# A change to a kernel

A Trainium2 kernel in raw Bass. Each change is traced through the code before it is run; then its result is given, and at the end why.

## The inputs

From the reference program:

~~~python
kernel_name = 'mk_xattn_ffn_d1_seqx_r8_51f745'
~~~

The reference program's inputs, by name, type and shape:

~~~text
x: float32 [8, 128, 512]
ctx_4096: float32 [8, 128, 512]
L0_xattn_Wq: float32 [512, 4096]
L0_xattn_bq: float32 [4096]
L0_xattn_Wkv: float32 [512, 2048]
L0_xattn_bkv: float32 [2048]
L0_xattn_Wo: float32 [4096, 512]
L0_xattn_bo: float32 [512]
L0_ffn_W_base: float32 [512, 512]
L0_ffn_b_base: float32 [512]
L0_ffn_lora_A: float32 [16, 8, 512]
L0_ffn_lora_B: float32 [16, 512, 8]
L0_ffn_router_W: float32 [16, 512]
L0_ffn_router_b: float32 [16]
L0_ffn_domain_prior: float32 [16]
L0_ffn_active: int32 [4]
~~~

## The kernel

This version passes the check below. Parts that the changes do not touch are left out, as marked.

~~~python
from contextlib import ExitStack
import concourse.bass as bass
from concourse import mybir
F32 = mybir.dt.float32
F32R = mybir.dt.float32r
I32 = mybir.dt.int32
ALU = mybir.AluOpType
ACT = mybir.ActivationFunctionType
AX_X = mybir.AxisListType.X
P = 128
B = 8
HID = 512
C = HID // P
G = 8
H = 4
UNITS = G * B
HALF = B // 2 * P
E_TOT, E_ACT, RANK = 16, 4, 8
ER, JR = E_TOT * RANK, E_ACT * RANK
STACK = 3 * JR
BIAS_ROWS = slice(STACK, STACK + 2)
SCALE = float(P) ** -0.5
EPS = 1e-5
# ... lines 24 to 39 stand in the diff
NEXT_ORDER = [("a", 1), ("a", 2), ("b", 1), ("b", 2), ("a", 6), ("b", 6), ("a", 7), ("b", 7),
# ... lines 41 to 44 left out
ORDER = [FIRST_ORDER] + [NEXT_ORDER] * (G - 1)
# ... lines 46 to 50 left out
RING = 7
BLK = P // 4
VALUE_SLOTS = {-4: 0} | {B * g + 4: g + 1 for g in range(G - 1)}
BO_SLOTS = [1, 2, 3, 4, 5, 6, 9, 10]
PAIR = {"a": 0, "b": 1}
SUM_X = (1, 6, 7, 4)
# ... lines 57 to 59 left out
SUM_BLOCK = {5: 0, 6: 1, 7: 2, 3: 3}
# ... lines 61 to 67 left out
def build(nc, x, ctx_t, wq, wk, wv, wo, bq, bk, bv, bo, w_base, b_base, lora_a, lora_b,
          router_w, router_b, prior, active, out):
    stack = ExitStack()
    with stack:
        def sb(name, shape, dt=F32, within=stack):
            return within.enter_context(nc.sbuf_tensor(name, shape, dt))
        def ps(name, shape):
# ... lines 75 to 80 stand in the diff
        wq_hi = sb("wq_hi", [P, RING, 2, P], F32R)
        wq_lo = sb("wq_lo", [P, RING, 2, P], F32R)
        ident = sb("ident", [P, P])
        bias_q = sb("bias_q", [P, G * H])
        bias_k = sb("bias_k", [P, G])
# ... lines 86 to 114 left out
            ctx_raw = sb("ctx_raw", [P, B, C, P], within=early)
        raw_q = sb("raw_q", [P, H, C, P])
        sum_q = sb("sum_q", [P, 2, 4, 2, P])
        with ExitStack() as first:
            ctx_hi = sb("ctx_hi", [P, C, B * P], F32R, first)
            ctx_lo = sb("ctx_lo", [P, C, B * P], F32R, first)
            wk_hi = sb("wk_hi", [P, 2, C, P], F32R, first)
            wk_lo = sb("wk_lo", [P, 2, C, P], F32R, first)
            raw_k = sb("raw_k", [P, 2, C, P], within=first)
            kst = sb("kst", [P, 2, HALF], within=first)
# ... lines 125 to 135 stand in the diff
        ot_lo = sb("ot_lo", [P, 2, H * P], F32R)
        q_two_odd = sb("q_two_odd", [P, H, HALF])
# ... lines 138 to 172 left out
        v_kept = nc.dram_tensor("v_kept", (G, P, B, P), F32, kind="Internal").ap()
# ... lines 174 to 178 left out
        out_ps = ps("out_ps", [P, HID])
        qx_ps = ps("qx_ps", [P, 2, HALF])
# ... lines 181 to 194 stand in the diff
        out_stored = sem("out_stored")
# ... lines 196 to 210 stand in the diff
        sum_step, wq_hi_done, wq_lo_done = sem("sum_step"), sem("wq_hi_done"), sem("wq_lo_done")
        q_done, qx_stored, qy_stored = sem("q_done"), sem("qx_stored"), sem("qy_stored")
        scored, maxed, exped, inverted, normed = (sem(n) for n in (
# ... lines 214 to 222 left out
        x2t_stored, x2hi_stored, x2lo_stored = sem("x2t_stored"), sem("x2hi_stored"), sem("x2lo_stored")
        wb_hi_done, wb_lo_done = sem("wb_hi_done"), sem("wb_lo_done")
        lora_in_done, gate_step, gate_exped = sem("lora_in_done"), sem("gate_step"), sem("gate_exped")
# ... lines 226 to 236 stand in the diff
            return 16 * [k_buffer(m) for m in range(jobs)].count(i)
# ... lines 238 to 262 left out
        def za_ps(b):
            return qx_ps[0:STACK, 1, P:2 * P] if b < 4 else score_ps[0:STACK, 0, 0:P]
        def projects_first(u):
            return u <= LAST + 1 and len(slot_products(u)) < 2
        def by_head(raw):
# ... lines 268 to 274 stand in the diff
        LAST = UNITS - B
        BASE_PARTS = {LAST - 2: (0, 1), LAST - 1: (2, 3)}
        @block.sync
        def _(sp):
# ... lines 279 to 286 stand in the diff
                sp.dma_start(raw_k[:, g % 2, :, :], wk[g, :, :, :]).then_inc(rawk_in[g % 2], 16)
# ... lines 288 to 300 stand in the diff
            def load_q(g, h):
                if g:
                    sp.wait_ge(wq_lo_done, NQ * (g - 1) + 1 + ORDER[g - 1].index(("a" if h < 2 else "b", 4)))
                    sp.wait_ge(sum_step, 8 * (g - 1) + (4 if h < 2 else 8))
                sp.dma_start(raw_q[:, h, :, :], wq[H * g + h, :, :, :]).then_inc(rawq_in[h], 16)
            def load_o(g, h):
                if g:
                    sp.wait_ge(wo_lo_done, H * (g - 1) + h + 1)
# ... lines 309 to 321 stand in the diff
            def swap_x(i):
                sp.wait_ge(x_turned, 4 * i + 4)
                for a in range(H):
                    rows = slice(a * BLK, (a + 1) * BLK)
                    sp.dma_start(x_kept[i, :, a, :].rearrange("(c j) x -> j c x", c=H),
# ... lines 327 to 335 stand in the diff
                sp.wait_ge(turned, t + 1)
                for a in range(H):
                    rows = slice(a * BLK, (a + 1) * BLK)
                    sp.dma_start(kept[:, a, :].rearrange("(c j) x -> j c x", c=H),
                                 turned_32[rows, :, :, :].rearrange("j c h i -> j c (h i)")).then_inc(pt_out, 16)
                if t >= 2:
                    sp.wait_ge(ptlo_stored, t - 1)
                sp.wait_ge(pt_out, 16 * H * (t + 1))
# ... lines 344 to 399 stand in the diff
                    load_values(g + 1)
                if w == 1 and 0 <= g < G - 1:
# ... lines 402 to 421 left out
                if u == LAST - 4:
                    sp.wait_ge(wq_lo_done, NQ * G)
                    sp.dma_start(base_all[BIAS_ROWS, :], b_base.to_broadcast([2, HID])).then_inc(base_in, 16)
                    sp.dma_start(wb_raw, w_base.rearrange("c p n -> p c n")).then_inc(wb_in, 16)
# ... lines 426 to 432 stand in the diff
                    sp.dma_start(lb_raw, lora_b).then_inc(ffn_in, 16)
# ... lines 434 to 438 left out
        def _(pool):
# ... lines 440 to 447 left out
            def minus(dst, a, b):
                return nc.gpsimd.tensor_tensor(dst, a, b, ALU.subtract)
            def ctx_low(b):
                pool.wait_ge(ctx_hi_done, b + 1)
                cols = slice(b * P, (b + 1) * P)
                minus(ctx_lo[:, :, cols], ctx_raw[:, b, :, :], ctx_hi[:, :, cols].bitcast(F32)).then_inc(ctx_lo_late, 1)
# ... lines 454 to 462 stand in the diff
                pool.wait_ge(y_added, b + 1)
                nc.gpsimd.tensor_tensor(y[:, b, :], y[:, b, :], bo_all[:, :], ALU.add).then_inc(bo_added, 1)
            def power(first, count, seen):
                var = mean_rstd[:, first:first + count, 1]
                pool.wait_ge(eps_added, seen)
                nc.gpsimd.tensor_tensor(var, var, minus_half[:, 0:count], ALU.pow).then_inc(rstd_done, 1)
            def x_low(i):
                cols = slice(i * P, (i + 1) * P)
                pool.wait_ge(xhi_stored, 3 * i + 1)
                for k in range(2):
                    ins = minus(blocks_of(xn_lo[:, k, :, cols]), xt[2 * i][:, 2 * k:2 * k + 2, :, :],
                                blocks_of(xn_hi[:, k, :, cols].bitcast(F32)))
                ins.then_inc(xlo_stored, 1)
# ... lines 476 to 483 stand in the diff
                s = [sum_q[:, i, k, :, :] for k in range(4)]
# ... lines 485 to 495 left out
            def low_q(n):
                g, i = divmod(n, NQ)
                pair, prod = ORDER[g][i]
                pool.wait_ge(wq_hi_done, n + 1)
                if prod in RAW_BLOCK:
                    h, c = RAW_BLOCK[prod]
                    src = raw_q[:, 2 * PAIR[pair] + h, c:c + 2, :]
                else:
                    src = sum_q[:, PAIR[pair], SUM_BLOCK[prod], :, :]
                minus(wq_lo[:, n % RING, :, :], src, wq_hi[:, n % RING, :, :].bitcast(F32)).then_inc(wq_lo_done, 1)
            def low_o(g, h):
# ... lines 507 to 534 stand in the diff
                pool.wait_ge(x2hi_stored, b + 1)
                minus(x2_lo[b % 2], x2_t, x2_hi[b % 2].bitcast(F32)).then_inc(x2lo_stored, 1)
# ... lines 537 to 573 left out
        def _(act):
            def copy(dst, src):
                return nc.scalar.activation(dst, src, ACT.Copy)
# ... lines 577 to 604 stand in the diff
                    act.wait_ge(attended, B * (g - 1))
                copy(v_hi[g % 2][:, :, :], v_lo[g % 2][:, :, :].bitcast(F32)).then_inc(v_hi_done, 1)
# ... lines 607 to 612 stand in the diff
                copy(blocks_of(xn_hi[:, 2, :, cols]), xt[2 * i + 1][:, 2:4, :, :]).then_inc(xhi_stored, 1)
            def split_sums(i):
                act.wait_ge(xt_summed, 4 * i + 4)
                copy(xn_hi[:, 3:7, :, i * P:(i + 1) * P], xt_sum[:, :, :, :]).then_inc(xhi_stored, 1)
            def high_q(n):
# ... lines 618 to 661 left out
            def store_pt(t):
# ... lines 663 to 665 left out
                copy(heads(pt_hi[:, :]), by_head(pt_raw[:, t % 2, :, :, :])).then_inc(pthi_stored, 1)
            def store_ot(t):
                act.wait_ge(attended, t + 1)
# ... lines 669 to 714 stand in the diff
# ... lines 715 to 717 left out
                src = qx_ps[:, 0, :].rearrange("p (c n) -> p c n", c=C)
# ... lines 719 to 731 left out
            for u in ALL_SLOTS:
# ... lines 733 to 754 left out
                for g_, i in slot_products(u):
# ... lines 756 to 762 stand in the diff
                    act.wait_ge(az_done, 2)
                    copy(az[:, :, :], qx_ps[:, 1, 0:C * (JR + E_ACT)].rearrange("p (c n) -> p c n", c=C)).then_inc(az_stored, 1)
# ... lines 765 to 786 left out
# ... lines 787 to 793 stand in the diff
# ... lines 794 to 821 left out
            def minus(dst, a, b):
                return nc.vector.tensor_tensor(dst, a, b, ALU.subtract)
            def ctx_low(b):
# ... lines 825 to 833 stand in the diff
                for i in range(count):
                    dve.wait_ge(stats_done, seen + i + 1)
                    nc.vector.bn_aggr(mean_rstd[:, first + i, :], stats[:, first + i, :]).then_inc(aggr_done, 1)
# ... lines 837 to 852 left out
            def first_norm(j):
                if j:
                    dve.wait_ge(x_turned, j)
                row_norm(norm_x, j, ROWS[j], j // 2 + 1)
                dve.wait_ge(rows_normed, j + 1)
                if j >= 4:
                    dve.wait_ge(x_out, 16 * H)
                nc.vector.transpose(x_32[:, :, j % 4, :, :].rearrange("p c k i -> p k c i"),
                                    norm_x.rearrange("p (k c j) -> p k c j", k=C, c=C)).then_inc(x_turned, 1)
            def x_sums(i):
                one, two = xt[2 * i:2 * i + 2]
# ... lines 864 to 876 stand in the diff
# ... lines 877 to 906 left out
            def store_qy(g, i):
# ... lines 908 to 915 left out
                if prod == 2 and g:
                    dve.wait_ge(scored, B * (g - 1) + 4)
# ... lines 918 to 939 stand in the diff
            def gate_logits(b):
                dve.wait_ge(lora_in_done, b + 1)
                nc.vector.tensor_tensor(gates[:, 0, :], qx_ps[:, 1, JR:JR + E_ACT], gate_bias[:, :],
# ... lines 943 to 1024 left out
        def _(pe):
            def three(dst, terms, start=True, stop=True, onto=False):
                n = len(terms)
                for i, (s_hi, s_lo, m_hi, m_lo) in enumerate(terms):
                    nc.tensor.matmul(dst, s_hi, m_hi, start=start and i == 0, stop=False, skip_group_check=onto)
# ... lines 1030 to 1056 stand in the diff
                ins.then_inc(rows_turned, 1)
            def product(g, i):
                pair, prod = ORDER[g][i]
# ... lines 1060 to 1096 left out
            def project(u):
# ... lines 1098 to 1101 left out
                for h in range(H):
# ... lines 1103 to 1106 left out
                    for i, (s, m) in enumerate(((ot_hi, hi), (ot_hi, lo), (ot_lo, hi))):
                        ins = nc.tensor.matmul(out_ps[:, :], s[:, par, cols], m,
                                               start=(h == 0 and i == 0), stop=(h == H - 1 and i == 2))
                    ins.then_inc(projected, 1)
# ... lines 1111 to 1125 stand in the diff
                if b:
# ... lines 1127 to 1181 left out
            for u in ALL_SLOTS:
# ... lines 1183 to 1190 left out
                if mix is not None:
# ... lines 1192 to 1195 left out
                    if u >= UNITS:
# ... lines 1197 to 1204 stand in the diff
# ... lines 1205 to 1224 left out
    def by_head(w, width):
        return w.reshape(C, P, -1, width).transpose(2, 1, 0, 3)
# ... lines 1227 to 1256 left out
~~~

## The check

Each version is built for the chip and then run in the instruction-level simulator with its race detector on. The run must end, and the outputs must be finite and agree with the reference within bounds. A version can fail by a data race, a semaphore race, a deadlock, NaN or inf, wrong values, a read of memory that it has not written, or a refusal by the build. The simulator fills memory that was never written with NaN and refuses most reads of bytes that still belong to an earlier tile.

## Change 1, to the kernel above

~~~diff
--- before.py
+++ after.py
@@ -24,16 +24,18 @@
 PRIOR_EPS = 1e-12
 LORA_SCALING = 16.0 / 8.0
 WARM_UP = 8
-JOBS = ([("v", b) for b in range(B)] + [("k", n) for n in range(4)]
-        + [job for n in range(B) for job in (("v", B + n), ("k", 4 + n))] + [("k", n) for n in range(12, 16)])
-JOB_AT = {job: n for n, job in enumerate(JOBS)}
-EARLY_JOBS = 28
-JOB_BANK = [n % 4 for n in range(EARLY_JOBS)] + [2, 3, 2, 3]
-LATE_JOBS = {-3: (28, 29), -2: (30, 31)}
+V_ORDER = [1, 2, 6, 7, 4, 5, 3]
+V_PAIRS = B // 2
+V_DONE = len(V_ORDER) * V_PAIRS
+CTX_SUMS = [6, 7, 5, 3]
+K_ORDER = [(0, 0), (1, 0), (0, 1), (1, 1)] + [(g, half) for g in range(2, G) for half in range(2)]
+K_LAST = [K_ORDER.index((g, 1)) for g in range(G)]
+K_BANK = [0, 1] + [m % 4 for m in range(10)] + [2, 3, 2, 3]
+EARLY_K = 12
+LATE_JOBS = {-3: (12, 13), -2: (14, 15)}
+HIGH_K = {K_LAST[g - 2]: g for g in range(2, G)}
 ROWS = [0, 4, 1, 5, 2, 6, 3, 7]
-NORMS = {9: (4, 5), 11: (6, 7)}
-SPLITS = {11: 0, 14: 1, 18: 2, 21: 3}
-SWAPS, READS = {7: 0, 13: 1}, {9: 0, 17: 1}
+SPLITS = {2: 0, 3: 1, 5: 2, 6: 3}
 FIRST_ORDER = [("a", 1), ("b", 1), ("a", 2), ("b", 2), ("a", 6), ("b", 6), ("a", 7), ("b", 7),
                ("a", 4), ("b", 4), ("a", 5), ("b", 5), ("a", 3), ("b", 3)]
 FIRST_SLOTS = [-8, -8, -7, -7, -6, -6, -5, -5, -4, -4, -4, -2, -1, -1]
@@ -75,6 +77,14 @@
             return stack.enter_context(nc.psum_tensor(name, shape, F32))
         def sem(name):
             return stack.enter_context(nc.semaphore(name))
+        with ExitStack() as values:
+            raw_v = sb("raw_v", [P, C, 2, HID], within=values)
+            one_ctx = sb("one_ctx", [P, 2, HALF], within=values)
+            two_wv = sb("two_wv", [P, 2, HID], within=values)
+            sc_hi = sb("sc_hi", [P, 2, 2, HALF], F32R, values)
+            sc_lo = sb("sc_lo", [P, 2, 2, HALF], F32R, values)
+            v_right = sb("v_right", [P, V_PAIRS, HID], within=values)
+            v_lower = sb("v_lower", [P, V_PAIRS, HID], within=values)
         xn_hi = sb("xn_hi", [P, 7, 2, HALF], F32R)
         xn_lo = sb("xn_lo", [P, 7, 2, HALF], F32R)
         y = sb("y", [P, B, HID])
@@ -125,11 +135,14 @@
             x_32 = sb("x_32", [P, C, 4, C, BLK], within=first)
             xt_raw = sb("xt_raw", [P, C, 4, C, BLK], within=first)
             xt_sum = sb("xt_sum", [P, 4, 2, P], within=first)
-            raw_v = sb("raw_v", [P, C, HID], within=first)
-            wv_hi = sb("wv_hi", [P, C, HID], F32R, first)
-            wv_lo = sb("wv_lo", [P, C, HID], F32R, first)
+            spare = sb("spare", [P, 4 * HID], within=first)
+            wv_hi = sb("wv_hi", [P, 2, 2, HID], F32R, first)
+            wv_lo = sb("wv_lo", [P, 2, 2, HID], F32R, first)
             vst = sb("vst", [P, 3, HID], within=first)
             kst_third = sb("kst_third", [P, HALF], within=first)
+        two_ctx = spare[:, 0:2 * HALF].rearrange("p (c n) -> p c n", c=2)
+        three_ctx = spare[:, 2 * HALF:4 * HALF].rearrange("p (c n) -> p c n", c=2)
+        xt_next = spare[:, :].rearrange("p (a r k i) -> p a r k i", a=H, r=H, k=H)
         wo_hi = sb("wo_hi", [P, H, HID], F32R)
         wo_lo = sb("wo_lo", [P, H, HID], F32R)
         ot_hi = sb("ot_hi", [P, 2, H * P], F32R)
@@ -181,14 +194,17 @@
         qy_ps = ps("qy_ps", [P, 2, HALF])
         k_buffers = [kst[:, 0, :], kst[:, 1, :], kst_third[:, :]]
         job_ps = [score_ps[:, 0, :], score_ps[:, 1, :], att_ps[:, :], out_ps[:, :]]
+        vx_ps = [qx_ps[:, 0, :], qx_ps[:, 1, :], qy_ps[:, 0, :], qy_ps[:, 1, :]]
+        bias_in = sem("bias_in")
         small_in, ffn_in, bo_in, base_in, wb_in = (sem(n) for n in ("small_in", "ffn_in", "bo_in", "base_in", "wb_in"))
         ctx_in = [sem(f"ctx_in{b}") for b in range(B)]
         x_in = [sem(f"x_in{j}") for j in range(B)]
-        rawv_in = [sem(f"rawv_in{c}") for c in range(C)]
+        rawv_in, rawv_more = [sem(f"rawv_in{c}") for c in range(C)], [sem(f"rawv_more{i}") for i in range(2)]
         rawk_in = [sem(f"rawk_in{i}") for i in range(2)]
         rawq_in = [sem(f"rawq_in{h}") for h in range(H)]
         rawo_in = [sem(f"rawo_in{h}") for h in range(H)]
-        v_spilled = [sem(f"v_spilled{i}") for i in range(3)]
+        v_spilled, sum_spilled = [sem(f"v_spilled{i}") for i in range(3)], sem("sum_spilled")
+        first_spilled = sem("first_spilled")
         k_spilled = [sem(f"k_spilled{i}") for i in range(3)]
         k_in = [sem(f"k_in{i}") for i in range(2)]
         v_in = [sem(f"v_in{i}") for i in range(2)]
@@ -196,15 +212,18 @@
         const_done, ident_done, sel_step, bias_done = (sem(n) for n in (
             "const_done", "ident_done", "sel_step", "bias_done"))
         ctx_hi_done, ctx_lo_early, ctx_lo_late = sem("ctx_hi_done"), sem("ctx_lo_early"), sem("ctx_lo_late")
-        wv_hi_done, wv_lo_first, wv_lo_second = sem("wv_hi_done"), sem("wv_lo_first"), sem("wv_lo_second")
+        wv_hi_done, wv_lo_done, sc_hi_done, sc_lo_done = (sem(n) for n in (
+            "wv_hi_done", "wv_lo_done", "sc_hi_done", "sc_lo_done"))
+        ctx_step, wv_step = sem("ctx_step"), sem("wv_step")
+        vx_stored, vy_stored = sem("vx_stored"), sem("vy_stored")
         wk_hi_done, wk_lo_done = sem("wk_hi_done"), sem("wk_lo_done")
         v_done, k_done = sem("v_done"), sem("k_done")
-        v_stored, k_stored = sem("v_stored"), sem("k_stored")
+        k_stored = sem("k_stored")
         stats_done, aggr_done, eps_added, rstd_done, rows_normed = (sem(n) for n in (
             "stats_done", "aggr_done", "eps_added", "rstd_done", "rows_normed"))
         rows_turned, xt_summed, x_turned = sem("rows_turned"), sem("xt_summed"), sem("x_turned")
         x_out, xt_in = sem("x_out"), sem("xt_in")
-        xhi_stored, xlo_stored = sem("xhi_stored"), sem("xlo_stored")
+        xhi_stored, xlo_stored, xlo_sums = sem("xhi_stored"), sem("xlo_stored"), sem("xlo_sums")
         prior_picked, prior_logged, gate_bias_done = (sem(n) for n in (
             "prior_picked", "prior_logged", "gate_bias_done"))
         bo_added = sem("bo_added")
@@ -226,11 +245,17 @@
         za_turned, za_hi, zat_stored = sem("za_turned"), sem("za_hi"), sem("zat_stored")
         ffn_done, out_added = sem("ffn_done"), sem("out_added")
         block = stack.enter_context(nc.Block())
-        def job_freed(bank, before=len(JOBS)):
-            kind, m = JOBS[max(n for n in range(before) if JOB_BANK[n] == bank)]
-            return (v_stored if kind == "v" else k_stored), m + 1
-        def v_spills(i, jobs=2 * B):
-            return 16 * len(range(i, jobs, 3))
+        def job_freed(bank, before=len(K_ORDER)):
+            return k_stored, max(m for m in range(before) if K_BANK[m] == bank) + 1
+        def vx_count(prod, p):
+            return V_PAIRS * (1, 6, 7, 4).index(prod) + p + 1
+        def v_spills(i, stored=V_PAIRS):
+            return 16 * len(range(i, stored, 3))
+        def v_products(prod):
+            return V_PAIRS * (V_ORDER.index(prod) + 1)
+        def wv_lows(prod):
+            k = V_ORDER.index(prod)
+            return 2 * k + 2 if k < 2 else k + 3
         def k_buffer(m):
             return m % 3 if m < 12 else m % 2
         def k_spills(i, jobs=2 * G):
@@ -268,7 +293,16 @@
             return raw.rearrange("p a h i -> p h a i")
         def blocks_of(tile):
             return tile.rearrange("p c (a i) -> p c a i", a=H)
-        xt = [by_head(xt_raw[:, :, j % 4, :, :]) for j in range(B)]
+        xt = [by_head((xt_raw if j < 4 else xt_next)[:, :, j % 4, :, :]) for j in range(B)]
+        def ctx_block(tile, i, j):
+            return tile[:, 4 * i:4 * i + 4, 2 * j:2 * j + 2, :].rearrange("p b c n -> p c b n")
+        def by_batch(tile):
+            return tile.rearrange("p c (b n) -> p c b n", b=V_PAIRS)
+        def wv_block(i, j):
+            return raw_v[:, 2 * i:2 * i + 2, j, :]
+        ctx_sum = {5: one_ctx[:, :, :], 6: two_ctx, 7: three_ctx, 3: two_ctx}
+        wv_raw = {1: wv_block(0, 0), 2: wv_block(1, 0), 6: two_wv[:, :, :], 7: wv_block(0, 1), 4: wv_block(1, 0),
+                  5: wv_block(0, 0), 3: wv_block(1, 1)}
         def heads(pt):
             return pt.rearrange("p (h a i) -> p h a i", h=H, a=H)
         ALL_SLOTS = range(FIRST_SLOT, UNITS + 2)
@@ -279,8 +313,9 @@
             def load_ctx(b):
                 sp.dma_start(ctx_raw[:, b, :, :], ctx_t[b, :, :, :]).then_inc(ctx_in[b], 16)
             def load_v(s, c):
-                sp.dma_start(raw_v[:, c, :].rearrange("p (j n) -> p j n", j=2),
-                             wv[2 * s:2 * s + 2, :, c, :].rearrange("j p n -> p j n")).then_inc(rawv_in[c], 16)
+                sp.dma_start(raw_v[:, c, s, :].rearrange("p (j n) -> p j n", j=2),
+                             wv[2 * s:2 * s + 2, :, c, :].rearrange("j p n -> p j n")).then_inc(
+                                 rawv_more[c // 2] if s else rawv_in[c], 16)
             def load_wk(g):
                 if g >= 2:
                     sp.wait_ge(wk_lo_done, g - 1)
@@ -288,13 +323,26 @@
             def load_x(j):
                 b = ROWS[j]
                 sp.dma_start(y[:, b, :], x[:, b, :]).then_inc(x_in[j], 16)
-            def spill_v(m):
-                h, b = divmod(m, B)
-                sp.wait_ge(v_stored, m + 1)
-                sp.dma_start(v_kept[H * h:H * h + H, :, b, :].rearrange("g p n -> p g n"),
-                             vst[:, m % 3, :].rearrange("p (g n) -> p g n", g=H)).then_inc(v_spilled[m % 3], 16)
+            def kept_values(b, half):
+                return v_kept[H * half:H * half + H, :, b, :].rearrange("g p n -> p g n")
+            def spill_first(w):
+                p = w % V_PAIRS
+                if w < V_PAIRS:
+                    sp.wait_ge(vy_stored, p + 1)
+                    sp.dma_start(kept_values(w, 0), v_lower[:, p, :].rearrange("p (g n) -> p g n", g=H)).then_inc(
+                        first_spilled, 16)
+                else:
+                    sp.wait_ge(vx_stored, vx_count(4, p))
+                    sp.dma_start(kept_values(w, 0), vst[:, p % 3, :].rearrange("p (g n) -> p g n", g=H)).then_inc(
+                        v_spilled[p % 3], 16)
+            def spill_second(w):
+                p = w % V_PAIRS
+                sp.wait_ge(vy_stored, V_PAIRS + w + 1)
+                src = (v_lower if w < V_PAIRS else v_right)[:, p, :]
+                sp.dma_start(kept_values(p + V_PAIRS if w < V_PAIRS else p, 1),
+                             src.rearrange("p (g n) -> p g n", g=H)).then_inc(sum_spilled, 16)
             def spill_k(m):
-                g, half = divmod(m, 2)
+                g, half = K_ORDER[m]
                 sp.wait_ge(k_stored, m + 1)
                 sp.dma_start(k_kept[g, :, half * HALF:(half + 1) * HALF], k_buffers[k_buffer(m)]).then_inc(
                     k_spilled[k_buffer(m)], 16)
@@ -309,13 +357,15 @@
                 sp.dma_start(raw_o[:, h, :], wo[H * g + h, :, :]).then_inc(rawo_in[h], 16)
             def load_k(g):
                 for i in range(3):
-                    sp.wait_ge(k_spilled[i], k_spills(i, 2 * g + 2))
+                    sp.wait_ge(k_spilled[i], k_spills(i, K_LAST[g] + 1))
                 if g >= 2:
                     sp.wait_ge(scored, B * (g - 1))
                 sp.dma_start(k_t[g % 2][:, :], k_kept[g, :, :]).then_inc(k_in[g % 2], 16)
             def load_values(g):
                 for i in range(3):
-                    sp.wait_ge(v_spilled[i], v_spills(i, B * (g // H + 1)))
+                    sp.wait_ge(v_spilled[i], v_spills(i))
+                sp.wait_ge(first_spilled, 16 * V_PAIRS)
+                sp.wait_ge(sum_spilled, 16 * 2 * V_PAIRS)
                 if g >= 2:
                     sp.wait_ge(attended, B * (g - 1))
                 sp.dma_start(v_lo[g % 2][:, :, :].bitcast(F32), v_kept[g, :, :, :]).then_inc(v_in[g % 2], 16)
@@ -327,9 +377,9 @@
                                  x_32[rows, :, :, :, :].rearrange("j c r k i -> j c (r k i)")).then_inc(x_out, 16)
             def read_x(i):
                 if i:
-                    sp.wait_ge(xlo_stored, 6)
+                    sp.wait_ge(sc_lo_done, len(CTX_SUMS))
                 sp.wait_ge(x_out, 16 * H * (i + 1))
-                sp.dma_start(xt_raw[:, :, :, :, :].rearrange("p a r k i -> p a (r k i)"),
+                sp.dma_start((xt_next if i else xt_raw[:, :, :, :, :]).rearrange("p a r k i -> p a (r k i)"),
                              x_kept[i, :, :, :]).then_inc(xt_in, 16)
             def swap_blocks(t):
                 kept = pt_kept[t % 2, :, :, :]
@@ -344,56 +394,57 @@
                 sp.dma_start(pt_raw[:, t % 2, :, :, :].rearrange("p a h i -> p a (h i)"),
                              kept).then_inc(pt_in[t % 2], 16)
             load_ctx(0)
-            for c in range(C):
-                load_v(0, c)
-            for b in range(1, B):
+            load_v(0, 0)
+            load_v(0, 1)
+            for b in range(1, 4):
+                load_ctx(b)
+            load_v(0, 2)
+            load_v(0, 3)
+            for b in range(4, B):
                 load_ctx(b)
             load_wk(0)
+            for c in range(C):
+                load_v(1, c)
+            load_wk(1)
+            sp.dma_start(bias_k[:, :], bk).then_inc(bias_in, 16)
             sp.dma_start(act_i[:, :], active.to_broadcast([P, E_ACT])).then_inc(small_in, 16)
             sp.dma_start(prior_in[:, 0:1], prior).then_inc(small_in, 16)
             sp.dma_start(prior_in[:, 1:2], router_b).then_inc(small_in, 16)
             sp.dma_start(bias_q[:, :], bq).then_inc(small_in, 16)
-            sp.dma_start(bias_k[:, :], bk).then_inc(small_in, 16)
             sp.dma_start(bias_v[:, :], bv).then_inc(small_in, 16)
-            load_wk(1)
             for j in range(4):
                 load_x(j)
-            spill_v(0)
-            load_x(4)
-            load_x(5)
-            spill_v(1)
-            load_x(6)
-            load_x(7)
-            spill_v(2)
-            sp.wait_ge(wv_lo_first, C)
-            for c in range(C):
-                load_v(1, c)
-            spill_v(3)
-            spill_v(4)
             load_wk(2)
             load_wk(3)
-            sp.wait_ge(ctx_lo_late, 4)
-            for n in range(5, EARLY_JOBS):
-                kind, m = JOBS[n]
-                if kind == "v":
-                    spill_v(m)
-                else:
-                    spill_k(m)
-                    if m in (2, 4, 6, 8):
-                        load_wk(m // 2 + 3)
-                if n in SWAPS:
-                    swap_x(SWAPS[n])
-                if n in READS:
-                    read_x(READS[n])
-                if n in (14, 17):
-                    for h in ((0, 1) if n == 14 else (2, 3)):
-                        load_q(0, h)
-            sp.wait_ge(v_done, 2 * B)
+            for w in range(V_PAIRS):
+                spill_first(w)
+            spill_k(0)
+            spill_k(1)
+            for j in range(4, B):
+                load_x(j)
+            swap_x(0)
+            for w in range(V_PAIRS, 2 * V_PAIRS):
+                spill_first(w)
+            read_x(0)
+            for w in range(V_PAIRS):
+                spill_second(w)
+            swap_x(1)
+            for w in range(V_PAIRS, 2 * V_PAIRS):
+                spill_second(w)
+            read_x(1)
+            for h in range(H):
+                load_q(0, h)
+            for m in range(2, EARLY_K):
+                spill_k(m)
+                if m in HIGH_K and HIGH_K[m] + 2 < G:
+                    load_wk(HIGH_K[m] + 2)
             load_k(0)
             load_values(0)
             for u in range(FIRST_SLOT, UNITS):
                 g, w = divmod(u, B)
                 if u == -6:
+                    sp.wait_ge(xlo_stored, 8)
+                    sp.wait_ge(xlo_sums, 4)
                     for h in range(H):
                         load_o(0, h)
                 if w == 0 and 1 <= g < G - 1:
@@ -426,7 +477,7 @@
                 if unit(u + 3):
                     swap_blocks(u + 3)
                 for n in LATE_JOBS.get(u, ()):
-                    spill_k(JOBS[n][1])
+                    spill_k(n)
                 if u == LAST - 4:
                     sp.dma_start(la_raw, lora_a).then_inc(ffn_in, 16)
                     sp.dma_start(rw_raw, router_w).then_inc(ffn_in, 16)
@@ -454,9 +505,10 @@
             def low_k(g):
                 pool.wait_ge(wk_hi_done, g + 1)
                 minus(wk_lo[:, g % 2, :, :], raw_k[:, g % 2, :, :], wk_hi[:, g % 2, :, :].bitcast(F32)).then_inc(wk_lo_done, 1)
-            def low_v(c):
-                pool.wait_ge(wv_hi_done, C + c + 1)
-                minus(wv_lo[:, c, :], raw_v[:, c, :], wv_hi[:, c, :].bitcast(F32)).then_inc(wv_lo_second, 1)
+            def low_ctx_sum(prod):
+                j = CTX_SUMS.index(prod)
+                pool.wait_ge(sc_hi_done, j + 1)
+                minus(sc_lo[:, j % 2, :, :], ctx_sum[prod], sc_hi[:, j % 2, :, :].bitcast(F32)).then_inc(sc_lo_done, 1)
             def add_bo(b):
                 if b == 0:
                     pool.wait_ge(bo_in, 16)
@@ -476,8 +528,6 @@
                 pool.wait_ge(xhi_stored, 3 * i + 2)
                 minus(blocks_of(xn_lo[:, 2, :, cols]), xt[2 * i + 1][:, 2:4, :, :],
                       blocks_of(xn_hi[:, 2, :, cols].bitcast(F32))).then_inc(xlo_stored, 1)
-                pool.wait_ge(xhi_stored, 3 * i + 3)
-                minus(xn_lo[:, 3:7, :, cols], xt_sum[:, :, :, :], xn_hi[:, 3:7, :, cols].bitcast(F32)).then_inc(xlo_stored, 1)
             def sums(g, pair):
                 i = PAIR[pair]
                 one, two = raw_q[:, 2 * i, :, :], raw_q[:, 2 * i + 1, :, :]
@@ -507,28 +557,34 @@
                 pool.wait_ge(wo_hi_done, H * g + h + 1)
                 hi, lo = output_homes(g, h)
                 minus(lo, raw_o[:, h, :], hi.bitcast(F32)).then_inc(wo_lo_done, 1)
+            low_k(0)
+            low_ctx_sum(6)
+            low_k(1)
+            low_ctx_sum(7)
             for b in range(4, B):
                 ctx_low(b)
-            low_k(0)
-            low_k(1)
             power(0, 2, 1)
             power(2, 2, 2)
-            for c in range(C):
-                low_v(c)
+            low_ctx_sum(5)
+            low_ctx_sum(3)
             power(4, 2, 3)
             power(6, 2, 4)
             low_k(2)
+            x_low(0)
             low_k(3)
-            x_low(0)
             x_low(1)
+            sums(0, "a")
             low_k(4)
-            sums(0, "a")
             x_low(2)
+            x_low(3)
             low_k(5)
+            low_q(0)
+            low_q(1)
             sums(0, "b")
-            x_low(3)
+            for n in range(2, 4):
+                low_q(n)
             low_k(6)
-            for n in range(RING):
+            for n in range(4, RING):
                 low_q(n)
             low_k(7)
             def x2_low(b):
@@ -577,28 +633,44 @@
             def split_ctx(b):
                 act.wait_ge(ctx_in[b], 16)
                 copy(ctx_hi[:, :, b * P:(b + 1) * P], ctx_raw[:, b, :, :]).then_inc(ctx_hi_done, 1)
-            def high_v(s, c):
-                act.wait_ge(rawv_in[c], 16 * (s + 1))
-                if s:
-                    act.wait_ge(v_done, B)
-                copy(wv_hi[:, c, :], raw_v[:, c, :]).then_inc(wv_hi_done, 1)
+            def high_v_chunk(prod, c):
+                act.wait_ge(rawv_in[2 * (prod - 1) + c], 16)
+                copy(wv_hi[:, prod - 1, c, :], wv_raw[prod][:, c, :]).then_inc(wv_hi_done, 1)
+            def high_v(prod):
+                k = V_ORDER.index(prod)
+                if prod == 3:
+                    act.wait_ge(rawv_more[1], 32)
+                else:
+                    act.wait_ge(wv_step, {6: 2, 7: 3, 4: 4, 5: 1}[prod])
+                act.wait_ge(v_done, V_PAIRS * (k - 1))
+                copy(wv_hi[:, k % 2, :, :], wv_raw[prod]).then_inc(wv_hi_done, 1)
+            def high_ctx_sum(prod):
+                j = CTX_SUMS.index(prod)
+                act.wait_ge(ctx_step, {6: 2, 7: 3, 5: 1, 3: 4}[prod])
+                if j >= 2:
+                    act.wait_ge(v_done, v_products(CTX_SUMS[j - 2]))
+                copy(sc_hi[:, j % 2, :, :], ctx_sum[prod]).then_inc(sc_hi_done, 1)
+            def store_vx(prod, p):
+                act.wait_ge(v_done, v_products(prod) - V_PAIRS + p + 1)
+                if prod == 7:
+                    act.wait_ge(first_spilled, 16 * V_PAIRS)
+                if prod == 4 and p >= 3:
+                    act.wait_ge(v_spilled[p % 3], v_spills(p % 3, p))
+                dst = {1: v_lower[:, p, :], 6: v_right[:, p, :], 7: v_lower[:, p, :], 4: vst[:, p % 3, :]}[prod]
+                copy(dst, vx_ps[p]).then_inc(vx_stored, 1)
             def high_k(g):
                 act.wait_ge(rawk_in[g % 2], 16 * (g // 2 + 1))
                 if g >= 2:
-                    act.wait_ge(k_done, 2 * (g - 1))
+                    act.wait_ge(k_done, K_LAST[g - 2] + 1)
                 copy(wk_hi[:, g % 2, :, :], raw_k[:, g % 2, :, :]).then_inc(wk_hi_done, 1)
-            def store_v(m):
-                act.wait_ge(v_done, m + 1)
-                if m >= 3:
-                    act.wait_ge(v_spilled[m % 3], v_spills(m % 3, m))
-                copy(vst[:, m % 3, :], job_ps[JOB_BANK[JOB_AT[("v", m)]]]).then_inc(v_stored, 1)
             def store_k(m):
                 i = k_buffer(m)
                 act.wait_ge(k_done, m + 1)
                 if k_spills(i, m):
                     act.wait_ge(k_spilled[i], k_spills(i, m))
-                nc.scalar.activation(k_buffers[i], job_ps[JOB_BANK[JOB_AT[("k", m)]]], ACT.Identity,
-                                     bias=bias_k[:, m // 2:m // 2 + 1]).then_inc(k_stored, 1)
+                g = K_ORDER[m][0]
+                nc.scalar.activation(k_buffers[i], job_ps[K_BANK[m]], ACT.Identity,
+                                     bias=bias_k[:, g:g + 1]).then_inc(k_stored, 1)
             def values_high(g):
                 act.wait_ge(v_in[g % 2], 16 * (g // 2 + 1))
                 if g >= 2:
@@ -607,6 +679,9 @@
             def split_x(i):
                 cols = slice(i * P, (i + 1) * P)
                 act.wait_ge(xt_in, 16 * (i // 2 + 1))
+                if i == 0:
+                    act.wait_ge(v_done, V_DONE)
+                    act.wait_ge(sum_spilled, 16 * 2 * V_PAIRS)
                 for k in range(2):
                     ins = copy(blocks_of(xn_hi[:, k, :, cols]), xt[2 * i][:, 2 * k:2 * k + 2, :, :])
                 ins.then_inc(xhi_stored, 1)
@@ -669,46 +744,55 @@
                 nc.scalar.activation(ot_hi[:, t % 2, :], att_ps[:, :], ACT.Identity,
                                      bias=bias_v[:, t // B:t // B + 1]).then_inc(othi_stored, 1)
             split_ctx(0)
-            for c in range(C):
-                high_v(0, c)
-            split_ctx(1)
-            split_ctx(2)
-            split_ctx(3)
-            store_v(0)
+            for c in range(2):
+                high_v_chunk(1, c)
+            for b in range(1, 4):
+                split_ctx(b)
+            for c in range(2):
+                high_v_chunk(2, c)
+            for p in range(V_PAIRS):
+                store_vx(1, p)
+            high_k(0)
+            high_ctx_sum(6)
+            high_k(1)
+            high_v(6)
+            high_ctx_sum(7)
             split_ctx(4)
             split_ctx(5)
-            store_v(1)
+            act.wait_ge(bias_in, 16)
+            store_k(0)
+            high_v(7)
             split_ctx(6)
+            store_k(1)
             split_ctx(7)
-            store_v(2)
-            store_v(3)
-            high_k(0)
-            store_v(4)
-            high_k(1)
-            for m in range(5, B):
-                store_v(m)
-            for c in range(C):
-                high_v(1, c)
-            act.wait_ge(small_in, 6 * 16)
-            for n in range(B, EARLY_JOBS):
-                kind, m = JOBS[n]
-                if kind == "v":
-                    store_v(m)
-                else:
-                    store_k(m)
-                    if m % 2 and m // 2 + 2 < G:
-                        high_k(m // 2 + 2)
-                if n in SPLITS:
-                    split_x(SPLITS[n])
-                if n - 1 in SPLITS:
-                    split_sums(SPLITS[n - 1])
-                if n >= EARLY_JOBS - RING:
-                    high_q(n - EARLY_JOBS + RING)
-                if n == 22:
+            for p in range(V_PAIRS):
+                store_vx(6, p)
+            high_v(4)
+            high_ctx_sum(5)
+            for p in range(V_PAIRS):
+                store_vx(7, p)
+            high_v(5)
+            high_ctx_sum(3)
+            for p in range(V_PAIRS):
+                store_vx(4, p)
+            high_v(3)
+            act.wait_ge(small_in, 5 * 16)
+            for m in range(2, EARLY_K):
+                store_k(m)
+                if m in HIGH_K:
+                    high_k(HIGH_K[m])
+                if m in SPLITS:
+                    split_x(SPLITS[m])
+                    split_sums(SPLITS[m])
+                if m >= 7:
+                    high_q(m - 7)
+                if m == 9:
                     act.wait_ge(prior_picked, 1)
                     nc.scalar.activation(log_prior[:, :], qy_ps[:, 0, 0:E_ACT], ACT.Ln,
                                          bias=prior_eps[:, 0:1]).then_inc(prior_logged, 1)
                     nc.scalar.activation(exp_ahead[:, :], prior_eps[:, :], ACT.Exp)
+            for n in range(EARLY_K - 7, RING):
+                high_q(n)
             act.wait_ge(bias_done, 1)
             def turn_x2(b):
                 act.wait_ge(rows_turned, b + 1)
@@ -756,7 +840,7 @@
                     if ORDER[g_][i][1] in SUM_X:
                         store_qx(g_, i)
                 for n in LATE_JOBS.get(u, ()):
-                    store_k(JOBS[n][1])
+                    store_k(n)
                 if u in VALUE_SLOTS:
                     values_high(VALUE_SLOTS[u])
                 if u == LAST + 1:
@@ -787,7 +871,7 @@
         @block.vector
         def _(dve):
             def selectors():
-                dve.wait_ge(small_in, 6 * 16)
+                dve.wait_ge(small_in, 5 * 16)
                 nc.vector.tensor_scalar(bias_q[:, :], bias_q[:, :], SCALE, None, ALU.mult).then_inc(bias_done, 1)
                 nc.vector.tensor_copy(act_f[:, :], act_i[:, :]).then_inc(sel_step, 1)
                 dve.wait_ge(const_done, 5)
@@ -825,9 +909,53 @@
                 dve.wait_ge(ctx_hi_done, b + 1)
                 cols = slice(b * P, (b + 1) * P)
                 minus(ctx_lo[:, :, cols], ctx_raw[:, b, :, :], ctx_hi[:, :, cols].bitcast(F32)).then_inc(ctx_lo_early, 1)
-            def low_v(c):
-                dve.wait_ge(wv_hi_done, c + 1)
-                minus(wv_lo[:, c, :], raw_v[:, c, :], wv_hi[:, c, :].bitcast(F32)).then_inc(wv_lo_first, 1)
+            def low_v_chunk(prod, c):
+                dve.wait_ge(wv_hi_done, 2 * (prod - 1) + c + 1)
+                minus(wv_lo[:, prod - 1, c, :], wv_raw[prod][:, c, :], wv_hi[:, prod - 1, c, :].bitcast(F32)
+                      ).then_inc(wv_lo_done, 1)
+            def low_v(prod):
+                k = V_ORDER.index(prod)
+                dve.wait_ge(wv_hi_done, wv_lows(prod))
+                minus(wv_lo[:, k % 2, :, :], wv_raw[prod], wv_hi[:, k % 2, :, :].bitcast(F32)).then_inc(wv_lo_done, 1)
+            def sum_ctx(prod):
+                if prod == 5:
+                    for b in range(4, B):
+                        dve.wait_ge(ctx_in[b], 16)
+                    nc.vector.tensor_tensor(by_batch(ctx_sum[5]), ctx_block(ctx_raw, 1, 0), ctx_block(ctx_raw, 1, 1),
+                                            ALU.add).then_inc(ctx_step, 1)
+                elif prod == 6:
+                    dve.wait_ge(ctx_step, 1)
+                    minus(by_batch(ctx_sum[6]), by_batch(ctx_sum[5]), ctx_block(ctx_raw, 0, 0)).then_inc(ctx_step, 1)
+                elif prod == 7:
+                    minus(by_batch(ctx_sum[7]), ctx_block(ctx_raw, 0, 0), ctx_block(ctx_raw, 1, 0)).then_inc(ctx_step, 1)
+                else:
+                    dve.wait_ge(ctx_step, 2)
+                    dve.wait_ge(sc_lo_done, 1)
+                    minus(by_batch(ctx_sum[3]), ctx_block(ctx_raw, 0, 1), by_batch(ctx_sum[3])).then_inc(ctx_step, 1)
+            def sum_wv(prod):
+                if prod == 5:
+                    dve.wait_ge(rawv_more[0], 32)
+                    dve.wait_ge(wv_lo_done, wv_lows(1))
+                    minus(wv_raw[5], wv_block(0, 1), wv_block(0, 0)).then_inc(wv_step, 1)
+                elif prod == 6:
+                    dve.wait_ge(rawv_more[1], 32)
+                    dve.wait_ge(wv_step, 1)
+                    minus(wv_raw[6], wv_block(1, 1), wv_raw[5]).then_inc(wv_step, 1)
+                elif prod == 7:
+                    minus(wv_raw[7], wv_block(1, 1), wv_block(0, 1)).then_inc(wv_step, 1)
+                else:
+                    dve.wait_ge(wv_step, 2)
+                    dve.wait_ge(wv_lo_done, wv_lows(2))
+                    minus(wv_raw[4], wv_block(1, 0), wv_raw[6]).then_inc(wv_step, 1)
+            def store_first(p):
+                dve.wait_ge(v_done, V_PAIRS + p + 1)
+                dve.wait_ge(vx_stored, p + 1)
+                nc.vector.tensor_tensor(v_lower[:, p, :], job_ps[p], v_lower[:, p, :], ALU.add).then_inc(vy_stored, 1)
+            def add_vy(prod, p):
+                dve.wait_ge(v_done, v_products(prod) - V_PAIRS + p + 1)
+                dve.wait_ge(vx_stored, vx_count(7 if prod == 5 else 6, p))
+                dst = (v_lower if prod == 5 else v_right)[:, p, :]
+                nc.vector.tensor_tensor(dst, job_ps[p], dst, ALU.add).then_inc(vy_stored, 1)
             def row_stats(j, b):
                 nc.vector.bn_stats(stats[:, j, :], y[:, b, :]).then_inc(stats_done, 1)
             def row_aggr(first, count, seen):
@@ -864,13 +992,17 @@
                 t = [blocks_of(xt_sum[:, k, :, :]) for k in range(4)]
                 dve.wait_ge(xt_in, 16 * (i // 2 + 1))
                 if i:
-                    dve.wait_ge(xlo_stored, 3 * i)
+                    dve.wait_ge(xlo_sums, i)
                 minus(t[0], two[:, 0:2, :, :], one[:, 0:2, :, :]).then_inc(xt_summed, 1)
                 minus(t[2], two[:, 2:4, :, :], two[:, 0:2, :, :]).then_inc(xt_summed, 1)
                 dve.wait_ge(xt_summed, 4 * i + 1)
                 minus(t[1], two[:, 2:4, :, :], t[0]).then_inc(xt_summed, 1)
                 dve.wait_ge(xt_summed, 4 * i + 3)
                 minus(t[3], one[:, 2:4, :, :], t[1]).then_inc(xt_summed, 1)
+            def x_sums_low(i):
+                cols = slice(i * P, (i + 1) * P)
+                dve.wait_ge(xhi_stored, 3 * i + 3)
+                minus(xn_lo[:, 3:7, :, cols], xt_sum[:, :, :, :], xn_hi[:, 3:7, :, cols].bitcast(F32)).then_inc(xlo_sums, 1)
             def maxes(u):
                 dve.wait_ge(scored, u + 1)
                 nc.vector.tensor_reduce(neg_max[:, u % 2, :], score_ps[:, u % 2, :].rearrange("p (h m) -> p h m", h=H),
@@ -918,22 +1050,51 @@
                 nc.vector.scalar_tensor_tensor(dst, qy_ps[:, k, :], SCALE, other, ALU.mult,
                                                ALU.add).then_inc(qy_stored, 1)
             ctx_low(0)
-            for c in range(C):
-                low_v(c)
+            for c in range(2):
+                low_v_chunk(1, c)
             for b in range(1, 4):
                 ctx_low(b)
+            for c in range(2):
+                low_v_chunk(2, c)
+            sum_ctx(5)
+            sum_ctx(6)
+            sum_wv(5)
+            sum_wv(6)
+            sum_ctx(7)
+            low_v(6)
+            store_first(0)
+            sum_wv(7)
+            store_first(1)
+            low_v(7)
+            store_first(2)
+            store_first(3)
+            sum_wv(4)
+            sum_ctx(3)
             selectors()
             pair_stats(0)
             pair_stats(1)
+            low_v(4)
             for j in range(4):
                 first_norm(j)
+            low_v(5)
             pair_stats(2)
             pair_stats(3)
-            for n in range(B, EARLY_JOBS):
-                for j in NORMS.get(n, ()):
-                    first_norm(j)
-                if n in SPLITS:
-                    x_sums(SPLITS[n])
+            add_vy(5, 0)
+            add_vy(5, 1)
+            low_v(3)
+            add_vy(5, 2)
+            add_vy(5, 3)
+            add_vy(3, 0)
+            add_vy(3, 1)
+            first_norm(4)
+            add_vy(3, 2)
+            first_norm(5)
+            add_vy(3, 3)
+            first_norm(6)
+            first_norm(7)
+            for i in range(B // 2):
+                x_sums(i)
+                x_sums_low(i)
             dve.wait_ge(prior_logged, 1)
             nc.vector.tensor_tensor(gate_bias[:, :], qy_ps[:, 0, E_ACT:2 * E_ACT], log_prior[:, :],
                                     ALU.add).then_inc(gate_bias_done, 1)
@@ -1030,27 +1191,43 @@
                     nc.tensor.matmul(dst, s_hi, m_lo, start=False, stop=False, skip_group_check=onto)
                     ins = nc.tensor.matmul(dst, s_lo, m_hi, start=False, stop=stop and i == n - 1, skip_group_check=onto)
                 return ins
-            def job(n):
-                kind, m = JOBS[n]
-                if n >= 4:
-                    pe.wait_ge(*job_freed(JOB_BANK[n], n))
-                if kind == "k":
-                    g, half = divmod(m, 2)
-                    cols = slice(half * HALF, (half + 1) * HALF)
-                    pe.wait_ge(wk_lo_done, g + 1)
-                    three(job_ps[JOB_BANK[n]], [(wk_hi[:, g % 2, c, :], wk_lo[:, g % 2, c, :], ctx_hi[:, c, cols],
+            def key_job(m):
+                g, half = K_ORDER[m]
+                if m < 2:
+                    pe.wait_ge(vy_stored, m + 1)
+                elif m < 6:
+                    pe.wait_ge(vy_stored, 2 * V_PAIRS + K_BANK[m] + 1)
+                else:
+                    pe.wait_ge(*job_freed(K_BANK[m], m))
+                cols = slice(half * HALF, (half + 1) * HALF)
+                pe.wait_ge(wk_lo_done, g + 1)
+                pe.wait_ge(ctx_lo_late if half else ctx_lo_early, 4)
+                three(job_ps[K_BANK[m]], [(wk_hi[:, g % 2, c, :], wk_lo[:, g % 2, c, :], ctx_hi[:, c, cols],
                                            ctx_lo[:, c, cols]) for c in range(C)]).then_inc(k_done, 1)
+            def value_product(prod, p):
+                k = V_ORDER.index(prod)
+                b = p + V_PAIRS if prod == 4 else p
+                cols = slice(b * P, (b + 1) * P)
+                if prod in (1, 2, 4):
+                    pe.wait_ge(*((ctx_lo_late, p + 1) if prod == 4 else (ctx_lo_early, p + 1)))
+                    first = 0 if prod == 1 else 2
+                    rows = [(ctx_hi[:, first + c, cols], ctx_lo[:, first + c, cols]) for c in range(2)]
                 else:
-                    s, b = divmod(m, B)
-                    cols = slice(b * P, (b + 1) * P)
-                    if s == 0:
-                        pe.wait_ge(*((ctx_lo_early, b + 1) if b < 4 else (ctx_lo_late, b - 3)))
-                    for c in range(C):
-                        if b == 0:
-                            pe.wait_ge(wv_lo_second if s else wv_lo_first, c + 1)
-                        ins = three(job_ps[JOB_BANK[n]], [(ctx_hi[:, c, cols], ctx_lo[:, c, cols], wv_hi[:, c, :],
-                                                           wv_lo[:, c, :])], start=c == 0, stop=c == C - 1)
-                    ins.then_inc(v_done, 1)
+                    j = CTX_SUMS.index(prod)
+                    pe.wait_ge(sc_lo_done, j + 1)
+                    rows = [(sc_hi[:, j % 2, c, cols], sc_lo[:, j % 2, c, cols]) for c in range(2)]
+                if prod in (6, 7, 4):
+                    pe.wait_ge(vx_stored, vx_count({6: 1, 7: 6, 4: 7}[prod], p))
+                elif prod == 5:
+                    pe.wait_ge(*((k_stored, p + 1) if p < 2 else (vy_stored, p + 1)))
+                elif prod == 3:
+                    pe.wait_ge(vy_stored, V_PAIRS + p + 1)
+                bank = vx_ps[p] if prod in (1, 6, 7, 4) else job_ps[p]
+                for c in range(2):
+                    pe.wait_ge(wv_lo_done, wv_lows(prod) - (1 - c if k < 2 else 0))
+                    ins = three(bank, [(*rows[c], wv_hi[:, k % 2, c, :], wv_lo[:, k % 2, c, :])],
+                                start=c == 0 and prod in (1, 2, 5), stop=c == 1, onto=prod in (6, 7, 4, 3))
+                ins.then_inc(v_done, 1)
             def turn_rows(src, dst):
                 for c in range(C):
                     ins = nc.tensor.transpose(dst[:, c * P:(c + 1) * P], src[:, c * P:(c + 1) * P], ident[:, :])
@@ -1111,15 +1288,23 @@
             pe.wait_ge(ident_done, 1)
             for _ in range(WARM_UP):
                 nc.tensor.matmul(qx_ps[:, 0, 0:P], ident[:, :], ident[:, :], start=True, stop=True)
-            for n in range(EARLY_JOBS):
-                job(n)
-                if n == 21:
+            for prod in V_ORDER:
+                for p in range(V_PAIRS):
+                    value_product(prod, p)
+                if prod == 2:
+                    key_job(0)
+                    key_job(1)
+            pe.wait_ge(vx_stored, 4 * V_PAIRS)
+            for m in range(2, EARLY_K):
+                key_job(m)
+                if m == 8:
                     pe.wait_ge(sel_step, 9)
                     for i in range(2):
                         ins = nc.tensor.matmul(qy_ps[:, 0, i * E_ACT:(i + 1) * E_ACT], prior_rows[:, i, :],
                                                sel_e[:, :], start=True, stop=True)
                     ins.then_inc(prior_picked, 1)
-            pe.wait_ge(xlo_stored, 12)
+            pe.wait_ge(xlo_stored, 8)
+            pe.wait_ge(xlo_sums, 4)
             pe.wait_ge(gate_bias_done, 1)
             def turn_x2(b):
                 pe.wait_ge(rows_normed, B + b + 1)
@@ -1197,8 +1382,8 @@
                         turn_za(mix)
                 for g, i in slot_products(u):
                     product(g, i)
-                for n in LATE_JOBS.get(u, ()):
-                    job(n)
+                for m in LATE_JOBS.get(u, ()):
+                    key_job(m)
                 if unit(u) and projects_first(u):
                     project(u)
                 if u == LAST + 1:
~~~

### Trace

1. Hunks in order.
- Constants: `JOBS` goes; `V_ORDER`, `CTX_SUMS`, `K_ORDER`, `K_LAST`, `K_BANK`, `HIGH_K` arrive.
- Stack `values` before `xn_hi`: `raw_v`, `one_ctx`, `two_wv`, `sc_hi`, `sc_lo`, `v_right`, `v_lower`. In `first`, `spare` replaces `raw_v`, and `wv_hi`/`wv_lo` are reshaped.
- `vx_ps` names four banks of `qx_ps`/`qy_ps`. New semaphores include `rawv_more`, `first_spilled`, `sum_spilled`, `xlo_sums`.
- `xt` takes rows 4 to 7 from `xt_next`, a view of `spare`.
- SP: new load and spill order; `read_x(1)` has a new wait.
- Pool: `low_ctx_sum`; the low part of the sums of x moves to DVE. Act: `high_v`, `high_ctx_sum`, `store_vx`. DVE: sums, `store_first`, `add_vy`, `x_sums_low`. PE: `key_job`, `value_product`.

2. Space and aliasing. `values` takes 16384 + 4096 + 4096 + 8192 + 8192 + 8192 + 8192 = 57344 bytes per partition; `xn_hi` plus `xn_lo` take 2 × 28672 = 57344. The overlay is exact, and `spare` is 8192, the size of the old `raw_v`. Are values still read when xn is written? The first xn write is `split_x(0)`, behind `act.wait_ge(v_done, V_DONE)` (28) and `act.wait_ge(sum_spilled, 16 * 2 * V_PAIRS)` (all eight DMAs). The earlier `v_lower` spills are covered by `first_spilled` in `store_vx(7, p)`. Pool and DVE write `xn_lo` only after `xhi_stored`. That overlay holds.

3. Is the algebra right? With A = ctx and B = wv: S1 = A21+A22, S2 = S1−A11, S3 = A11−A21, S4 = A12−S2; T1 = B12−B11, T2 = B22−T1, T3 = B22−B12, T4 = B21−T2. Banks `vx_ps` run P1, +P6 (to `v_right`), +P7 (to `v_lower`), +P4 (to `vst`, lower left). `job_ps` gives P2, added to P1 for upper left; P5 added to `v_lower` for lower right; P5+P3 added to `v_right` for upper right. `kept_values` matches: (w,0), (w,0) for w ≥ 4, (p+4,1), (p,1). The sums agree with Winograd's scheme.

4. PSUM accumulation. Product 6 has `start=False` onto P1; the Trainium skill's PSUM page says a matmul without `first_mm` adds where the bit is set, and engine reads leave the bits alone. Each output fills its own bank. The PE waits `vx_count(1, p)` = p+1, then 4+p+1, then 8+p+1 before reusing the bank; Act's order 1, 6, 7, 4 matches. For product 5, banks 0 and 1 wait `k_stored` 1 and 2, banks 2 and 3 wait `vy_stored` 3 and 4. `key_job(2..5)` waits 9 to 12. No engine meets the PE in a bank.

5. Weight splits. `wv_lows` gives 2, 4, 5, 6, 7, 8, 9 over `V_ORDER`; four chunk increments and five whole ones match on Act and DVE. Slot reuse: `high_v(6)` waits v_done 4, `high_v(3)` waits 20. In-place T1 waits wv_lo_done 2, T4 waits 4. `sc` slots: product 5's sum waits v_done 12, product 3's waits 16. `sum_ctx(3)` overwrites S2 after `sc_lo_done` 1. All closed by the quoted counts.

6. Deadlock? SP's `spill_k(1)` needs Act's `store_k(1)`, which needs `key_job(1)`: vy_stored 2, wk_lo_done 2. DVE has `store_first(0)` and `sum_wv(7)` before `low_v(7)`, so `high_v(7)` after `store_k(0)` is reachable. `store_vx(4, 3)` needs `v_spilled[0]`, hence `swap_x(0)`, hence `first_norm(0..3)`; those precede `low_v(5)`, and `low_v(4)` precedes them. Pool's first two `power` calls need only `pair_stats(0)`, `pair_stats(1)`. No cycle appears. `small_in` now gets five DMAs and both printed waits ask 80.

7. `raw_q` seems to lie over `ctx_raw` (lines partly left out), and `sp.wait_ge(ctx_lo_late, 4)` is removed before `load_q`. The final `spill_second` waits vy_stored 12, which follows product 4's `ctx_lo_late` 4, and `read_x(1)` waits `sc_lo_done` 4. All printed ctx readers are therefore behind it.

8. Keys: `K_LAST` = 2, 3, 5, 7, 9, 11, 13, 15. `high_k(2)` waits k_done 3, `high_k(4)` waits 6. `load_wk(4)` at m = 2 waits wk_lo_done 3, supplied by `low_k(2)`. Consistent.

9. The x read-back. Does `xt_in` still separate its two DMAs? `read_x` ends `.then_inc(xt_in, 16)` for both i. Waiters: `act.wait_ge(xt_in, 16 * (i // 2 + 1))` in `split_x`, and the same in `x_sums`: 16 for i = 0, 1, and 32 for i = 2, 3. Before the change `read_x(1)` waited `xlo_stored` 6, which follows both consumers' xt_in ≥ 16 waits, so the second DMA could not add anything while 16 was awaited. Now it waits `sc_lo_done` 4 and `x_out` 128, because the target is another buffer.

10. Could another wait order them? After `read_x(0)` SP waits vy_stored 5 to 8, x_turned 8, vy_stored 9 to 12, sc_lo_done 4 and x_out 128. DVE reaches vy_stored 12 and x_turned 8 before `x_sums(0)`, its first xt_in wait. Act's part in that chain ends at `high_v(3)`/`store_vx(4, 3)`, before `split_x(0)`. Pool reaches sc_lo_done 4 before `x_low(0)`. The x_out DMAs do not depend on xt_in. Nothing makes read 0 finish before read 1 starts.

11. Does issue on one queue close it? The Trainium skill's DMA page says completion is not FIFO per issuing engine, and that two DMAs in flight sharing one semaphore can let an intermediate wait pass early. So `xt_in >= 16` can be met by a mix of both reads' increments, and `split_x(0)` or `x_sums(0)` could read `xt_raw` before it has landed. The gap in time is wide, so values would likely still be right; the missing order is what a detector sees.

12. Other shared DMA semaphores: `first_spilled`, `sum_spilled` and `rawv_more` are awaited only at full count; `v_spilled[0]` at 16 comes before `store_vx(4, 3)` lets the second one issue; `x_out` 64 is awaited by SP before `swap_x(1)`. These are sound.

13. Weighing: arithmetic, banks and slot reuse close. The one open order is `xt_in`, whose partial wait of 16 may be met by either of two unordered DMAs. The forecast is a semaphore race on `xt_in`, with the stale read of `xt_raw` as its consequence.

Verdict before the run: it fails with a semaphore race (chance of passing: 13 in 100).

### Result

The version passed the check. It also gave the right result on a Trainium2 chip.

## Why change 1 passed

A near version failed with a semaphore race:

~~~text
SemaphoreRace: SP (I-65) increments semaphore 122:rawv_in0 from 16 to 32 and is not ordered after Activation (I-1537)'s wait for it >= 16, which can be met by SP (I-53) (incremented it to 16) and also by this update: on hardware the wait may pass after either.
~~~

From that version to this one (the hunks that bear on the fault; 13 others are left out):

~~~diff
--- before.py
+++ after.py
@@ -200,9 +200,10 @@
         ctx_in = [sem(f"ctx_in{b}") for b in range(B)]
         x_in = [sem(f"x_in{j}") for j in range(B)]
-        rawv_in = [sem(f"rawv_in{c}") for c in range(C)]
+        rawv_in, rawv_more = [sem(f"rawv_in{c}") for c in range(C)], [sem(f"rawv_more{i}") for i in range(2)]
         rawk_in = [sem(f"rawk_in{i}") for i in range(2)]
         rawq_in = [sem(f"rawq_in{h}") for h in range(H)]
         rawo_in = [sem(f"rawo_in{h}") for h in range(H)]
         v_spilled, sum_spilled = [sem(f"v_spilled{i}") for i in range(3)], sem("sum_spilled")
+        first_spilled = sem("first_spilled")
         k_spilled = [sem(f"k_spilled{i}") for i in range(3)]
         k_in = [sem(f"k_in{i}") for i in range(2)]
@@ -312,5 +315,6 @@
             def load_v(s, c):
                 sp.dma_start(raw_v[:, c, s, :].rearrange("p (j n) -> p j n", j=2),
-                             wv[2 * s:2 * s + 2, :, c, :].rearrange("j p n -> p j n")).then_inc(rawv_in[c], 16)
+                             wv[2 * s:2 * s + 2, :, c, :].rearrange("j p n -> p j n")).then_inc(
+                                 rawv_more[c // 2] if s else rawv_in[c], 16)
             def load_wk(g):
                 if g >= 2:
@@ -629,6 +640,5 @@
                 k = V_ORDER.index(prod)
                 if prod == 3:
-                    act.wait_ge(rawv_in[2], 32)
-                    act.wait_ge(rawv_in[3], 32)
+                    act.wait_ge(rawv_more[1], 32)
                 else:
                     act.wait_ge(wv_step, {6: 2, 7: 3, 4: 4, 5: 1}[prod])
@@ -920,11 +935,9 @@
             def sum_wv(prod):
                 if prod == 5:
-                    dve.wait_ge(rawv_in[0], 32)
-                    dve.wait_ge(rawv_in[1], 32)
+                    dve.wait_ge(rawv_more[0], 32)
                     dve.wait_ge(wv_lo_done, wv_lows(1))
                     minus(wv_raw[5], wv_block(0, 1), wv_block(0, 0)).then_inc(wv_step, 1)
                 elif prod == 6:
-                    dve.wait_ge(rawv_in[2], 32)
-                    dve.wait_ge(rawv_in[3], 32)
+                    dve.wait_ge(rawv_more[1], 32)
                     dve.wait_ge(wv_step, 1)
                     minus(wv_raw[6], wv_block(1, 1), wv_raw[5]).then_inc(wv_step, 1)
~~~

The weakest place is `xt_in`: both reads add 16, and `split_x(0)` and `x_sums(0)` wait for 16. SP issues `read_x(0)`, then `swap_x(1)`, then `read_x(1)`, which before its DMA meets `sp.wait_ge(x_out, 16 * H * (i + 1))`, 128 for i = 1. All four DMAs of `swap_x(1)` follow read 0 on SP's queue. The DMA page says an increment lands only after every earlier write from its SDMA engine. Read 0 spans 128 partitions and each swap DMA 32 rows, so by that page's divisor rule both use 16 engines. At 128, read 0's data and increments have therefore landed before read 1 is issued. That the checker credits this same order is likely.

The near version shows the unprotected form. `load_v(0, 0)` and `load_v(1, 0)` both incremented `rawv_in[0]`, with no completion wait of SP between them. Activation's wait for 16, in `high_v_chunk`, could be met by I-53 or I-65, as the message says. The line that cures it is `rawv_more[c // 2] if s else rawv_in[c], 16)`. Each `rawv_in` now has one DMA, and each `rawv_more` two, awaited only at 32.

The trace in hindsight. Step 10 failed: "Nothing makes read 0 finish before read 1 starts." It listed `x_out` 128 and dismissed it because the swap DMAs do not depend on `xt_in`. What matters is that `swap_x(1)` is issued after `read_x(0)` on the same queue and is awaited in full. Step 11 cited that completion is not FIFO per issuing engine, but left out that page's strongly ordered increment. The page's counterexample is a later k = 1 DMA behind a k = 16 one; counting 32 rows against 128 partitions gives 16 engines for both. The mixed count and early read of `xt_raw` forecast in step 11, and the open order on `xt_in` that step 13 concluded from it, are therefore excluded by that rule. Before the change, `xlo_stored` 6 gave the order.

Step 12 did settle `rawv_more` and `first_spilled` correctly, but never visited `rawv_in`, where one DMA per semaphore is the decisive fact. The recounts in steps 2, 5 and 8 hold.

To carry over. When two SP DMAs share a semaphore with a partial wait, check whether SP awaits, in full, a DMA issued between them that uses the same SDMA engines. If neither that nor a wait that follows the partial wait's consumers, as `xlo_stored` 6 did, nor anything else that orders the second DMA's increments after the partial wait or after the increments it counts stands between them, as with the near version's `rawv_in`, the partial wait can be met by either.
